# Hand-over between the two graph-attention layers: layer-norm work for early layer-two chunks moved into the layer-one tail, with reordered PE, ACT, DVE and Pool tails and moved waits

A Trainium2 kernel in raw Bass, reviewed for correctness before it was run.

## The reference

~~~python
import numpy as np
import jax
import jax.numpy as jnp
def _softmax(x, axis=-1):
    return jax.nn.softmax(x, axis=axis)
def _gelu(x):
    return jax.nn.gelu(x, approximate=True)
def _silu(x):
    return jax.nn.silu(x)
def _sigmoid(x):
    return jax.nn.sigmoid(x)
def _layernorm(x, axis=-1, eps=1e-05):
    m = jnp.mean(x, axis=axis, keepdims=True)
    v = jnp.var(x, axis=axis, keepdims=True)
    return (x - m) / jnp.sqrt(v + eps)
def _scatter_add(tgt, idx, src, axis=0):
    return tgt.at[idx].add(src)
def _segment_sum(src, seg, n):
    return jax.ops.segment_sum(src, seg, n)
kernel_name = 'mk_adj_seq_d2_adj_r2_edc3fb'
def setup_inputs(seed: int=0):
    np.random.seed(seed)
    _w = jnp.asarray
    def _rec_inputs():
        import jax
        import jax.numpy as jnp
        _gk = jax.random.key(seed)
        x = -0.0002928 + 1 * jax.random.normal(jax.random.fold_in(_gk, 1), (64, 128, 256), jnp.float32)
        _a = jax.random.bernoulli(jax.random.fold_in(_gk, 2), 0.015625, (64, 128, 128))
        _a = jnp.logical_or(_a, jnp.swapaxes(_a, -1, -2))
        _a = jnp.logical_or(_a, jnp.eye(128, dtype=bool))
        _af = _a.astype(jnp.float32)
        adj = _af
        return (x, adj)
    x, adj = _rec_inputs()
    def _L0_gnn_setup():
        import jax, jax.numpy as jnp
        import numpy as np
        import math
        D_MODEL = 256
        NHEAD = 8
        HEAD_DIM = D_MODEL // NHEAD
        LN_EPS = 1e-05
        def _layernorm(x, g, b):
            mu = jnp.mean(x, axis=-1, keepdims=True)
            var = jnp.mean(jnp.square(x - mu), axis=-1, keepdims=True)
            return (x - mu) * jax.lax.rsqrt(var + LN_EPS) * g + b
        key = jax.random.key(seed)
        ks = jax.random.split(key, 12)
        B, N, D = (4, 1024, D_MODEL)
        s = 1.0 / math.sqrt(D)
        inp = {'hidden': jax.random.normal(ks[0], (B, N, D), jnp.float32), 'adjacency': (jax.random.uniform(ks[1], (B, N, N)) > 0.98).astype(jnp.float32), 'Wq': jax.random.normal(ks[2], (D, D), jnp.float32) * s, 'bq': jnp.zeros((D,), jnp.float32), 'Wk': jax.random.normal(ks[3], (D, D), jnp.float32) * s, 'bk': jnp.zeros((D,), jnp.float32), 'Wv': jax.random.normal(ks[4], (D, D), jnp.float32) * s, 'bv': jnp.zeros((D,), jnp.float32), 'Wo': jax.random.normal(ks[5], (D, D), jnp.float32) * s, 'bo': jnp.zeros((D,), jnp.float32), 'g1': jnp.ones((D,), jnp.float32), 'b1': jnp.zeros((D,), jnp.float32), 'g2': jnp.ones((D,), jnp.float32), 'b2': jnp.zeros((D,), jnp.float32), 'Wf1': jax.random.normal(ks[6], (D, 4 * D), jnp.float32) * s, 'bf1': jnp.zeros((4 * D,), jnp.float32), 'Wf2': jax.random.normal(ks[7], (4 * D, D), jnp.float32) * (1.0 / math.sqrt(4 * D)), 'bf2': jnp.zeros((D,), jnp.float32)}
        return inp
    _L0_gnn_all = _L0_gnn_setup()
    _L0_gnn_in = {k: v for k, v in _L0_gnn_all.items() if k in ('Wq', 'bq', 'Wk', 'bk', 'Wv', 'bv', 'Wo', 'bo', 'g1', 'b1', 'g2', 'b2', 'Wf1', 'bf1', 'Wf2', 'bf2')}
    del _L0_gnn_all
    def _L1_gnn_setup():
        import jax, jax.numpy as jnp
        import numpy as np
        EPS = 1e-06
        ALPHA = 0.2
        def layer_norm(x, g, b):
            mu = jnp.mean(x, axis=-1, keepdims=True)
            var = jnp.mean(jnp.square(x - mu), axis=-1, keepdims=True)
            return (x - mu) * jax.lax.rsqrt(var + EPS) * g + b
        def graph_attention(x, bias, W, a_src, a_dst):
            B, N, D = x.shape
            H, Dh = a_src.shape
            h = jnp.einsum('bnd,dhk->bhnk', x, W.reshape(D, H, Dh))
            s = jnp.einsum('bhnk,hk->bhn', h, a_src)
            t = jnp.einsum('bhnk,hk->bhn', h, a_dst)
            e = jax.nn.leaky_relu(s[:, :, :, None] + t[:, :, None, :], ALPHA)
            e = e + bias[:, None, :, :]
            attn = jax.nn.softmax(e, axis=-1)
            out = jnp.einsum('bhij,bhjk->bhik', attn, h)
            return out.transpose(0, 2, 1, 3).reshape(B, N, H * Dh)
        key = jax.random.key(seed)
        ks = jax.random.split(key, 8)
        B, N, D, H = (2, 1024, 256, 8)
        Dh = D // H
        sc = 1.0 / np.sqrt(D)
        return {'x': jax.random.normal(ks[0], (B, N, D), jnp.float32), 'bias': jax.random.normal(ks[1], (B, N, N), jnp.float32), 'W1': jax.random.normal(ks[2], (D, D), jnp.float32) * sc, 'a_src1': jax.random.normal(ks[3], (H, Dh), jnp.float32) * sc, 'a_dst1': jax.random.normal(ks[4], (H, Dh), jnp.float32) * sc, 'g1': jnp.ones((D,), jnp.float32), 'b1': jnp.zeros((D,), jnp.float32), 'W2': jax.random.normal(ks[5], (D, D), jnp.float32) * sc, 'a_src2': jax.random.normal(ks[6], (1, D), jnp.float32) * sc, 'a_dst2': jax.random.normal(ks[7], (1, D), jnp.float32) * sc, 'g2': jnp.ones((D,), jnp.float32), 'b2': jnp.zeros((D,), jnp.float32)}
    _L1_gnn_all = _L1_gnn_setup()
    _L1_gnn_in = {k: v for k, v in _L1_gnn_all.items() if k in ('W1', 'a_src1', 'a_dst1', 'g1', 'b1', 'W2', 'a_src2', 'a_dst2', 'g2', 'b2')}
    del _L1_gnn_all
    return {'x': x, 'adj': adj, 'L0_gnn_Wq': _L0_gnn_in['Wq'], 'L0_gnn_bq': _L0_gnn_in['bq'], 'L0_gnn_Wk': _L0_gnn_in['Wk'], 'L0_gnn_bk': _L0_gnn_in['bk'], 'L0_gnn_Wv': _L0_gnn_in['Wv'], 'L0_gnn_bv': _L0_gnn_in['bv'], 'L0_gnn_Wo': _L0_gnn_in['Wo'], 'L0_gnn_bo': _L0_gnn_in['bo'], 'L0_gnn_g1': _L0_gnn_in['g1'], 'L0_gnn_b1': _L0_gnn_in['b1'], 'L0_gnn_g2': _L0_gnn_in['g2'], 'L0_gnn_b2': _L0_gnn_in['b2'], 'L0_gnn_Wf1': _L0_gnn_in['Wf1'], 'L0_gnn_bf1': _L0_gnn_in['bf1'], 'L0_gnn_Wf2': _L0_gnn_in['Wf2'], 'L0_gnn_bf2': _L0_gnn_in['bf2'], 'L1_gnn_W1': _L1_gnn_in['W1'], 'L1_gnn_a_src1': _L1_gnn_in['a_src1'], 'L1_gnn_a_dst1': _L1_gnn_in['a_dst1'], 'L1_gnn_g1': _L1_gnn_in['g1'], 'L1_gnn_b1': _L1_gnn_in['b1'], 'L1_gnn_W2': _L1_gnn_in['W2'], 'L1_gnn_a_src2': _L1_gnn_in['a_src2'], 'L1_gnn_a_dst2': _L1_gnn_in['a_dst2'], 'L1_gnn_g2': _L1_gnn_in['g2'], 'L1_gnn_b2': _L1_gnn_in['b2']}
def reference(x, adj, L0_gnn_Wq, L0_gnn_bq, L0_gnn_Wk, L0_gnn_bk, L0_gnn_Wv, L0_gnn_bv, L0_gnn_Wo, L0_gnn_bo, L0_gnn_g1, L0_gnn_b1, L0_gnn_g2, L0_gnn_b2, L0_gnn_Wf1, L0_gnn_bf1, L0_gnn_Wf2, L0_gnn_bf2, L1_gnn_W1, L1_gnn_a_src1, L1_gnn_a_dst1, L1_gnn_g1, L1_gnn_b1, L1_gnn_W2, L1_gnn_a_src2, L1_gnn_a_dst2, L1_gnn_g2, L1_gnn_b2):
    import jax
    import jax.numpy as jnp
    def _L0_gnn_ref(hidden, adjacency, Wq, bq, Wk, bk, Wv, bv, Wo, bo, g1, b1, g2, b2, Wf1, bf1, Wf2, bf2):
        import jax, jax.numpy as jnp
        import numpy as np
        import math
        D_MODEL = 256
        NHEAD = 8
        HEAD_DIM = D_MODEL // NHEAD
        LN_EPS = 1e-05
        def _layernorm(x, g, b):
            mu = jnp.mean(x, axis=-1, keepdims=True)
            var = jnp.mean(jnp.square(x - mu), axis=-1, keepdims=True)
            return (x - mu) * jax.lax.rsqrt(var + LN_EPS) * g + b
        B, N, D = hidden.shape
        H, Hd = (NHEAD, HEAD_DIM)
        normed = _layernorm(hidden, g1, b1)
        q = (normed @ Wq + bq).reshape(B, N, H, Hd).transpose(0, 2, 1, 3)
        k = (normed @ Wk + bk).reshape(B, N, H, Hd).transpose(0, 2, 1, 3)
        v = (normed @ Wv + bv).reshape(B, N, H, Hd).transpose(0, 2, 1, 3)
        logits = jnp.einsum('bhnd,bhmd->bhnm', q, k) / math.sqrt(Hd)
        adj = adjacency[:, None, :, :]
        logits = logits + (2.0 * adj - 1.0)
        weights = jax.nn.softmax(logits, axis=-1)
        weights = weights * (0.25 + 0.75 * adj)
        weights = weights / jnp.maximum(weights.sum(axis=-1, keepdims=True), 1e-06)
        attended = jnp.einsum('bhnm,bhmd->bhnd', weights, v)
        attended = attended.transpose(0, 2, 1, 3).reshape(B, N, D)
        hidden = hidden + attended @ Wo + bo
        h2 = _layernorm(hidden, g2, b2)
        ff = jax.nn.gelu(h2 @ Wf1 + bf1, approximate=False) @ Wf2 + bf2
        return hidden + ff
    def _L1_gnn_ref(x, bias, W1, a_src1, a_dst1, g1, b1, W2, a_src2, a_dst2, g2, b2):
        import jax, jax.numpy as jnp
        import numpy as np
        EPS = 1e-06
        ALPHA = 0.2
        def layer_norm(x, g, b):
            mu = jnp.mean(x, axis=-1, keepdims=True)
            var = jnp.mean(jnp.square(x - mu), axis=-1, keepdims=True)
            return (x - mu) * jax.lax.rsqrt(var + EPS) * g + b
        def graph_attention(x, bias, W, a_src, a_dst):
            B, N, D = x.shape
            H, Dh = a_src.shape
            h = jnp.einsum('bnd,dhk->bhnk', x, W.reshape(D, H, Dh))
            s = jnp.einsum('bhnk,hk->bhn', h, a_src)
            t = jnp.einsum('bhnk,hk->bhn', h, a_dst)
            e = jax.nn.leaky_relu(s[:, :, :, None] + t[:, :, None, :], ALPHA)
            e = e + bias[:, None, :, :]
            attn = jax.nn.softmax(e, axis=-1)
            out = jnp.einsum('bhij,bhjk->bhik', attn, h)
            return out.transpose(0, 2, 1, 3).reshape(B, N, H * Dh)
        attn_in = layer_norm(x, g1, b1)
        attn = graph_attention(attn_in, bias, W1, a_src1, a_dst1) + x
        attn_in2 = layer_norm(attn, g2, b2)
        out = graph_attention(attn_in2, bias, W2, a_src2, a_dst2) + attn
        return out
    x = _L0_gnn_ref(x, adj, L0_gnn_Wq, L0_gnn_bq, L0_gnn_Wk, L0_gnn_bk, L0_gnn_Wv, L0_gnn_bv, L0_gnn_Wo, L0_gnn_bo, L0_gnn_g1, L0_gnn_b1, L0_gnn_g2, L0_gnn_b2, L0_gnn_Wf1, L0_gnn_bf1, L0_gnn_Wf2, L0_gnn_bf2)
    x = _L1_gnn_ref(x, adj, L1_gnn_W1, L1_gnn_a_src1, L1_gnn_a_dst1, L1_gnn_g1, L1_gnn_b1, L1_gnn_W2, L1_gnn_a_src2, L1_gnn_a_dst2, L1_gnn_g2, L1_gnn_b2)
    return x
_drawn_inputs = setup_inputs
def setup_inputs(seed=0):
    import zlib
    import numpy as np
    out = dict(_drawn_inputs(seed))
    spreads = {'L0_gnn_bq': (0.0, 0.304),
     'L0_gnn_bk': (0.0, 0.8),
     'L0_gnn_bv': (0.0, 0.1),
     'L0_gnn_bo': (0.0, 0.1),
     'L0_gnn_g1': (1.0, 0.2),
     'L0_gnn_b1': (0.0, 0.1),
     'L0_gnn_g2': (1.0, 0.2),
     'L0_gnn_b2': (0.0, 0.1),
     'L0_gnn_bf1': (0.0, 0.1),
     'L0_gnn_bf2': (0.0, 0.1),
     'L1_gnn_g1': (1.0, 0.2),
     'L1_gnn_b1': (0.0, 0.1),
     'L1_gnn_g2': (1.0, 0.2),
     'L1_gnn_b2': (0.0, 0.1)}
    factors = {'L1_gnn_a_src1': 5.222, 'L1_gnn_a_src2': 3.045}
    for name, (base, spread) in spreads.items():
        noise = np.random.default_rng([zlib.crc32(name.encode()), seed]).standard_normal(out[name].shape)
        drawn = base * np.exp(spread * noise) if base else spread * noise
        out[name] = jnp.asarray(drawn.astype(out[name].dtype))
    for name, factor in factors.items():
        out[name] = (out[name] * factor).astype(out[name].dtype)
    return out
~~~

## The kernel before

This version passed the check below.

Parts that the change does not touch are left out, as marked.

~~~python
from contextlib import ExitStack
import concourse.bass as bass
from concourse import mybir
F32 = mybir.dt.float32
F32R = mybir.dt.float32r
ALU = mybir.AluOpType
ACT = mybir.ActivationFunctionType
AX = mybir.AxisListType.X
P = 128
D = 256
KT = D // P
G = 4
W4 = G * P
H = 8
HD = D // H
HA = HD + 1
FF = 4 * D
FT = FF // P
LOGIT_SCALE = HD ** -0.5
LOG_3_4 = -0.2876820724517809
ROW_LIMIT = 4.6e28
HEAD_GROUPS = ((0, 3), (3, 3), (6, 2))
FACTOR_SHIFT = 40.0
RATIO_LIMIT = 5.5e34
FACTOR_LIMIT = 6.4e17
# ... lines 26 to 29 left out
def build(nc, x, adj, wq, bq, wk, bk, wv, bv, wo, bo, g1, b1, g2, b2, wf1, bf1, wf2, bf2,
          w1, as1, ad1, lg1, lb1, w2, as2, ad2, lg2, lb2, out):
    NG = x.shape[0]
    NC = NG // G
    assert x.shape[1:] == (P, D) and NC >= 4 and NC % 2 == 0
    adj_kept = nc.dram_tensor("adj_kept", [NC, P, G * P], F32, kind="Internal").ap()
    ctx = ExitStack()
    with ctx:
        def sb(name, shape, dt=F32):
            return ctx.enter_context(nc.sbuf_tensor(name, shape, dt))
        def sem(name):
            return ctx.enter_context(nc.semaphore(name))
# ... lines 42 to 78 left out
        REGION = 60 * 1024
# ... lines 80 to 154 left out
        CA, CB, CC, CD = 0, NC, 2 * NC, 3 * NC
        BK = ctx.enter_context(nc.psum_tensor("BK", [P, 8, 512], F32))
        F = [BK[:, 6, :], BK[:, 7, :]]
        LE = BK[:, 0:4, :].rearrange("p r (q n) -> p r q n", n=P)
        O_ps = BK[:, 4, 0:H * HA].rearrange("p (h c) -> p h c", c=HA)
        ROWS_PS = F[1]
# ... lines 161 to 201 left out
        C_START, Y_START = 1, 16
        EPS = {CA: eps_l0, CB: eps_l0, CC: eps_l1, CD: eps_l1}
        def nm_count(c, first):
            return c if first == CA else c - (CC - NC)
        def xs(i, g):
# ... lines 207 to 232 left out
        def _(dve):
            def stats(c, i, g):
                dve.bn_stats(st[:, g, :], xs(i, g)).then_inc(ln_st, 1)
            def aggr(c):
                for g in range(G):
                    dve.bn_aggr(mv[:, g, :], st[:, g, :]).then_inc(ln_mv, 1)
            def normalise(c, i, graphs=range(G)):
                dve.wait_ge(ln_rs, c + 1)
                wait_for(dve, ln_t, c * KT)
                for g in graphs:
                    dve.tensor_scalar(xn[:, g, :], xs(i, g), mv[:, g, 0:1], rstd[:, g:g + 1],
                                      ALU.subtract, ALU.mult).then_inc(ln_xn, 1)
            def ln_lo(c):
                for kt in range(KT):
                    dve.wait_ge(ln_xh, c * KT + kt + 1)
                    dve.tensor_tensor(xl[:, kt, :], F[kt][:], xh[:, kt, :].bitcast(F32), ALU.subtract).then_inc(ln_xl, 1)
            def block_turn(c):
                dve.wait_ge(ln_xn, (c + 1) * G)
                wait_for(dve, ln_ld, (c - CB - 1) * 256)
                blocks = xn[:].rearrange("p g (b n) -> p b g n", n=32)
# ... lines 253 to 283 left out
            for g in range(G):
                stats(0, 0, g)
            dve.wait_ge(ln_st, G)
            aggr(0)
            setup_at["constants"] = steps[0]
            normalise(0, 0)
            dve.wait_ge(w_cols, 16 * len(first_cols))
            dve.wait_ge(w_qkv, 48)
            split("wq", 8)
# ... lines 293 to 304 left out
            def setup_biases():
                dve.wait_ge(w_late, 16 * (len(later_cols) + 2))
                dve.wait_ge(setup_pe, 2)
                done(dve.tensor_tensor(bo_bc[:], BK[:, 5, 0:D], bo_bc[:], ALU.add))
# ... lines 309 to 426 left out
            def a_step(i, half, par):
                first, tail = (isinstance(i, int) and i == n for n in (0, NC))
                for pp in range(2):
# ... lines 430 to 459 left out
                    if pp == 0 and not tail:
                        a_stats(i, half, par, (2, 3))
                        dve.wait_ge(ln_st, (i + CA + 2) * G)
                    if back:
                        a_resid(*((i - 2, 2) if pp == 0 else (i - 1, 0)), s - 2)
# ... lines 465 to 474 left out
            def b_step(i, half, par):
                final = isinstance(i, int) and i == NC - 1
                c = CC if final else CB + 1 if i == 0 else i + CB + 2
                for f in range(FT):
                    if f == 1 and i != NC - 2:
                        dve.wait_ge(ln_st, (c + 1) * G)
                    if f == 6 and i == 0:
                        dve.wait_ge(ln_st, (CB + 3) * G)
                    dve.wait_ge(b_gh, i * FT + f + 1)
                    dve.tensor_tensor(gl[:, f, :], gf[f % 2][:], gh[:, f, :].bitcast(F32), ALU.subtract).then_inc(b_gl, 1)
# ... lines 485 to 502 left out
                    if final and f == 5:
                        dve.wait_ge(b_x, 3 * G)
                        dve.wait_ge(ln_mv, (CC + 1) * G)
                        for g in range(G):
                            stats(CC + 1, 1, g)
                    if final and f == 6:
                        dve.wait_ge(ln_st, (CC + 2) * G)
                        dve.wait_ge(ln_xn, (CC + 1) * G)
                        aggr(CC + 1)
                    if final and f == 7:
                        dve.wait_ge(ln_mv, (CC + 2) * G)
                        for g in range(G):
                            stats(CC + 2, 2, g)
# ... lines 516 to 556 left out
            def far_stats(i):
                c = i + CC + 3
                wraps = isinstance(i, int) and i >= NC - 3
                nxt = i + 3 - NC if wraps else i + 3
                dve.wait_ge(ln_mv, c * G)
                if wraps:
                    dve.wait_ge(c_x, C_START + (nxt + 1) * G)
                for g in range(G):
                    stats(c, nxt, g)
# ... lines 566 to 575 left out
            def c_recip(i, par):
                dve.wait_ge(c_ev, i * len(HEAD_GROUPS) + len(HEAD_GROUPS))
                wait_for(dve, c_att, i * G + C_START)
                dve.reciprocal(crec[:], o_sb[par][:].rearrange("p g (h c) -> p g h c", c=HA)[:, :, :, HD]).then_inc(c_rec, 1)
            def d_bias(i, par):
# ... lines 581 to 588 left out
            def d_scale(i, par):
# ... lines 590 to 592 left out
                for g in range(G):
                    dve.scalar_tensor_tensor(out=pp[0][:, g, :], in0=BK[:, 4 * par + g, 0:P], scalar=f_col[:, g:g + 1], in1=gts(i, g),
                                             op0=ALU.max, op1=ALU.mult).then_inc(d_pp, 1)
            def d_norms(i, half, par, first, last):
                if first == 0:
                    dve.wait_ge(y_out[par], half * 16 + Y_START)
                dve.wait_ge(d_o, i * G + last + 1)
                dve.reciprocal(crec[:, first:last + 1, 0:1], BK[:, 4 * par + first:4 * par + last + 1, D:D + 1]).then_inc(d_rec, 1)
                dve.wait_ge(d_rec, i * 3 + min(first, 2) + 1)
                for g in range(first, last + 1):
                    dve.wait_ge(d_xb, i * G + g + 1)
                    dve.scalar_tensor_tensor(out=y_sb[par][:, g, :], in0=BK[:, 4 * par + g, 0:D], scalar=crec[:, g, 0:1],
                                             in1=xs(i, g), op0=ALU.mult, op1=ALU.add).then_inc(d_y, 1)
            def d_lo(i, par, kt):
                dve.wait_ge(ln_xh, (i + CD) * KT + kt + 1)
                dve.tensor_tensor(xld[par][:, kt, :], ln_bank(i, par, kt), xhd[par][:, kt, :].bitcast(F32), ALU.subtract).then_inc(ln_xl, 1)
            def c1_step(i, half, par):
# ... lines 610 to 617 left out
                if back:
                    c_scale(i - 1, 2)
                    c_scale(i - 1, 3)
                dve.wait_ge(ln_st, (i + CC + 3) * G)
                dve.wait_ge(ln_nm, nm_count(i + CC + 1, CC))
                if back:
                    row_shifts(i)
                aggr(i + CC + 2)
                if back and not (isinstance(i, int) and i == 1):
                    c_recip(i - 2, par)
                if back:
                    c_scale(i - 1, 4)
                    c_scale(i - 1, 5)
                if back:
                    row_limits(i, par)
                if back:
                    c_scale(i - 1, 6)
                    c_scale(i - 1, 7)
                lo_part(i + 1, 1 - par)
                dve.wait_ge(c_bq, i + 1)
                hb_out(i, par, 0)
                far_stats(i)
            chunks(dve, b_step)
            dve.wait_ge(b_x, NG)
            looped(dve, c1_step, tail=4)
            last = (NC - 1) % 2
            hb_out(NC - 1, last, 1)
            for h in range(4):
                c_scale(NC - 1, h)
            c_recip(NC - 2, 1 - last)
            for h in range(4, H):
                c_scale(NC - 1, h)
            d_lo(1, 1, 0)
            d_lo(1, 1, 1)
            c_recip(NC - 1, last)
            def c2_step(i, half, par):
                at = i if isinstance(i, int) else 2
                back, old = at >= 1, at >= 2
                more, ahead, far = (not (isinstance(i, int) and i >= NC - n) for n in (1, 2, 3))
                older = (i - 2, half - 1, par)
                prev = (i - 1, half - (1 - par), 1 - par)
                if ahead:
                    dve.wait_ge(ln_nm, nm_count(i + CD + 1, CD))
                    dve.wait_ge(ln_st, (i + CD + 3) * G)
                if old:
                    d_norms(*older, 2, 3)
                if ahead:
                    aggr(i + CD + 2)
                if far:
                    dve.wait_ge(ln_mv, (i + CD + 3) * G)
                    stats(i + CD + 3, i + 3, 0)
                    stats(i + CD + 3, i + 3, 1)
                if back:
                    d_scale(i - 1, 1 - par)
                if far:
                    stats(i + CD + 3, i + 3, 2)
                    stats(i + CD + 3, i + 3, 3)
                d_bias(i, par)
                if back:
                    d_norms(*prev, 0, 0)
                if more and at >= 1:
                    d_lo(i + 1, 1 - par, 0)
                if i == 0:
                    d_cap(i)
                if back:
                    d_norms(*prev, 1, 1)
                if more and at >= 1:
                    d_lo(i + 1, 1 - par, 1)
            chunks(dve, c2_step)
            d_cap(NC - 1)
            d_norms(NC - 2, NC // 2 - 1, 0, 2, 3)
            d_scale(NC - 1, 1)
            d_norms(NC - 1, NC // 2 - 1, 1, 0, 0)
            d_norms(NC - 1, NC // 2 - 1, 1, 1, 1)
            d_norms(NC - 1, NC // 2 - 1, 1, 2, 3)
        @block.sync
        def _(sp):
            def gate(sem, value):
                if isinstance(value, int) and value <= 0:
                    return
                sp.wait_ge(sem, value)
                sp.sem_inc(sp_gates, 1)
            def kp(w):
                return w.rearrange("(k p) n -> p k n", p=P)
            def load_adj(i, par):
                blocks = adj[bass.ds(i * G, G)].rearrange("g (r p) (c n) -> c p g r n", p=32, n=32)
# ... lines 704 to 709 left out
            def load_a(i, half, par):
# ... lines 711 to 719 left out
                if isinstance(i, int) and i == 1:
                    sp.wait_ge(w_cols, 16 * len(first_cols))
                    for w, name in ((wf1, "wf1"), (wf2, "wf2")):
                        sp.dma_start(stage[name][:], kp(w)).then_inc(w_ff, 16)
# ... lines 724 to 771 left out
        def _(pool):
            pool.sem_inc(c_att, C_START)
            pool.sem_inc(c_x, C_START)
            pool.memset(ident[:], 0.0).then_inc(s_ident, 1)
            pool.memset(neg_half[:], -0.5).then_inc(s_ident, 1)
# ... lines 777 to 782 left out
            for r in range(2):
                pool.memset(v_sb[r][:], 1.0).then_inc(s_clear, 1)
            def add_bias(i, first, bias, signal):
                for g in range(G):
                    if first == CD and g == 2 and i > 1:
                        pool_cap(i - 1)
                    pool.wait_ge(ln_xn, (i + first) * G + G)
                    pool.tensor_tensor(xs(i, g), xs(i, g), bias[:], ALU.add).then_inc(signal, 1)
            def pool_cap(i):
                pool.wait_ge(d_ex, i * 3 + 1)
                pool.tensor_scalar(b_row[:], b_row[:], ROW_LIMIT, None, ALU.min).then_inc(d_cp, 1)
            def setup_gain(name, gain_at):
                w = stage[name]
                pool.wait_ge(w_late, 16 * (len(later_cols) + 2))
                pool.tensor_tensor(scaled[name][:], w[:],
                                   cols[:, gain_at:gain_at + KT].unsqueeze(2).to_broadcast([P, KT, w.shape[2]]),
                                   ALU.mult).then_inc(setup_pool, 1)
            def setup_lo(name, from_stage, hi_step):
                hi, lo = whl[name]
                n_out = stage[name].shape[2]
                pool.wait_ge(setup_act, hi_step)
                pool.tensor_tensor(lo[:, :, 0:n_out], (stage if from_stage else scaled)[name][:],
                                   hi[:, :, 0:n_out].bitcast(F32), ALU.subtract).then_inc(setup_pool, 1)
            def rstd_of(c, eps):
                pool.wait_ge(ln_mv, c * G + G)
                pool.tensor_tensor(ve[:], mv[:, :, 1], eps[:], ALU.add).then_inc(ln_ve, 1)
                pool.wait_ge(ln_ve, c + 1)
                pool.tensor_tensor(rstd[:], ve[:], neg_half[:], ALU.pow).then_inc(ln_rs, 1)
            def neg_mean_of(c, first):
                pool.wait_ge(ln_rs, c + 1)
                pool.tensor_tensor(ve[:], mv[:, :, 0], rstd[:], ALU.mult).then_inc(ln_mr, 1)
                pool.wait_ge(ln_mr, nm_count(c, first))
                pool.tensor_tensor(neg_mr[:], zero_g[:], ve[:], ALU.subtract).then_inc(ln_nm, 1)
                pool.wait_ge(ln_nm, nm_count(c, first))
            rstd_of(0, EPS[CA])
            for first, last in ((CA, NC - 1), (CB, NC - 1), (CC, NC - 1), (CD, NC - 1)):
                def norms(i, half, par, first=first):
                    final = isinstance(i, int) and i == NC - 1
                    if first == CC:
                        add_bias(i, CC, c1_bc, c_xb)
                        if not (isinstance(i, int) and i < 2):
                            residual_share(i - 2, par)
                    if first == CB:
                        add_bias(i, CB, bf2_bc, b_xb)
                    if first == CA and not (isinstance(i, int) and i == 0):
                        add_bias(i, CA, bo_bc, a_xb)
                    if first == CD:
                        add_bias(i, CD, c2_bc, d_xb)
                        if not (isinstance(i, int) and i >= NC - 2):
                            pool.wait_ge(ln_xn, (i + CD + 2) * G)
                            rstd_of(i + CD + 2, EPS[CD])
                            neg_mean_of(i + CD + 2, CD)
                    elif first == CC:
                        pool.wait_ge(ln_xn, (i + CC + 2) * G)
                        rstd_of(i + CC + 2, EPS[CC])
                        neg_mean_of(i + CC + 2, CC)
                    elif first == CB:
                        for c in ((CB + 1, CB + 2) if i == 0 else () if i == NC - 2 else (CC,) if i == NC - 1 else (i + CB + 2,)):
                            pool.wait_ge(ln_xn, c * G)
                            rstd_of(c, EPS[CC if c == CC else CB])
                    else:
                        pool.wait_ge(ln_xn, (i + first + 1) * G)
                        rstd_of(i + first + 1, EPS[first + NC] if final else EPS[first])
                        neg_mean_of(i + first + 1, first)
                    if first == CA and isinstance(i, int) and i == 0:
                        pool.wait_ge(w_ff, 32)
                        setup_gain("wf1", 10)
                        pool.wait_ge(setup_dve, setup_at["biases"])
                        add_bias(0, CA, bo_bc, a_xb)
                    if first == CA and isinstance(i, int) and i == 1:
                        setup_lo("wf1", False, 1)
# ... lines 854 to 863 left out
                def residual_share(i, par):
                    for g in range(G):
                        pool.wait_ge(c_rec, i + 1)
                        wait_for(pool, c_x, i * G + C_START)
                        pool.tensor_tensor(atc[:, g, :].rearrange("p (h d) -> p h d", d=HD),
                                           o_sb[par][:, g, :].rearrange("p (h c) -> p h c", c=HA)[:, :, 0:HD],
                                           crec[:, g, :].unsqueeze(2).to_broadcast([P, H, HD]), ALU.mult).then_inc(c_att, 1)
                def residual_sum(i):
                    for g in range(G):
                        pool.wait_ge(c_xb, i * G + g + 1)
                        pool.wait_ge(c_att, i * G + g + 1 + C_START)
                        pool.tensor_tensor(xs(i, g), atc[:, g, :], xs(i, g), ALU.add).then_inc(c_x, 1)
                if first == CB:
                    pool.wait_ge(a_x, NG)
                    pool.memset(sd[:], 0.0).then_inc(d_clear, 1)
                    for r in range(2):
                        pool.memset(hc[r][:, :, D:D + 1], 1.0).then_inc(d_clear, 1)
                if first == CC:
                    pool.wait_ge(setup_dve, setup_at["all"])
                    pool.wait_ge(ln_xn, (CC + 1) * G)
                    rstd_of(CC + 1, EPS[CC])
                    neg_mean_of(CC + 1, CC)
                (looped if first == CC else chunks)(pool, norms)
                if first == CC:
                    residual_share(NC - 2, NC % 2)
                    residual_sum(NC - 2)
                    residual_share(NC - 1, (NC - 1) % 2)
                    residual_sum(NC - 1)
        @block.scalar
        def _(act):
            def load_columns(vectors, signal):
                for vec, at in vectors:
                    n = vec.shape[0] // P
                    with nc.allow_non_contiguous_dma("a vector as columns"):
                        act.dma_start(cols[:, at:at + n], vec.rearrange("(k p) -> p k", p=P)).then_inc(signal, 16)
            load_columns(first_cols, w_cols)
            for dst, r in ((bo_bc, bo), (bf2_bc, bf2)):
                act.dma_start(dst[:], r.partition_broadcast(P)).then_inc(w_late, 16)
            load_columns(later_cols, w_late)
            def setup_hi(name, from_stage, after_pool):
                act.wait_ge(setup_pool, after_pool)
                act.wait_ge(w_ff, 32)
                act.activation(whl[name][0][:, :, 0:stage[name].shape[2]], (stage if from_stage else scaled)[name][:],
                               ACT.Copy).then_inc(setup_act, 1)
            def ln_hi(c):
                for kt in range(KT):
                    act.wait_ge(ln_t, c * KT + kt + 1)
                    act.activation(xh[:, kt, :], F[kt][:], ACT.Copy).then_inc(ln_xh, 1)
# ... lines 912 to 937 left out
            def a_att_copy(s):
                act.wait_ge(a_at, s + 1)
                wait_for(act, a_wo, s)
                act.activation(att_t[:], AT_ps, ACT.Copy).then_inc(a_ac, 1)
            def normalise(i, first, graphs):
                if isinstance(i, int) and i == NC - 1:
                    if first == CD:
                        return
                    nxt = 0
                else:
                    nxt = i + 1
                c = i + first + 1
                act.wait_ge(ln_nm, nm_count(c, first))
                act.wait_ge(ln_t, c * KT)
                for g in graphs:
                    act.activation(xn[:, g, :], xs(nxt, g), ACT.Identity, scale=rstd[:, g:g + 1],
                                   bias=neg_mr[:, g:g + 1]).then_inc(ln_xn, 1)
            def a_step(i, half, par):
                first, tail = (isinstance(i, int) and i == n for n in (0, NC))
# ... lines 957 to 1073 left out
            def d_hi(i, par, kt):
                act.wait_ge(ln_t, (i + CD) * KT + kt + 1)
                act.activation(xhd[par][:, kt, :], ln_bank(i, par, kt), ACT.Copy).then_inc(ln_xh, 1)
            def d_h_out(i, par, g):
# ... lines 1078 to 1083 left out
            def d_exps(i, par):
                for n, (dst, at, scale) in enumerate(((b_row, 0, 0.8), (e_row, P, 1.0), (f_row, P, 0.2))):
                    act.wait_ge(d_tb, i + 1)
                    wait_for(act, d_ft, i)
                    act.activation(dst[:], T_ps[par][:, at:at + P], ACT.Exp, bias=turn_bias[:, n:n + 1], scale=scale).then_inc(d_ex, 1)
            def d_f_out(i, par):
                act.wait_ge(d_ft, i + 1)
                wait_for(act, d_pp, i * G)
                act.activation(f_col[:], FC_ps[par], ACT.Copy).then_inc(d_fc, 1)
            def bq_out(i, par):
                act.wait_ge(r_t, i + 1)
                wait_for(act, c_o, (i - 1) * H)
                row = ROWS_PS[:].rearrange("p (g c) -> p g c", c=P)[:, :, 8:8 + H]
                act.activation(bq_sb[par][:], row, ACT.Copy).then_inc(c_bq, 1)
                act.activation(hb_view(par)[:, :, :, HD], row, ACT.Copy).then_inc(c_one, 1)
            def c_out_copy(i, par, k):
                first, heads = HEAD_GROUPS[k]
                if k == 0:
                    wait_for(act, c_att, (i - 1) * G + C_START)
                act.wait_ge(c_o, i * H + first + heads)
                act.activation(o_sb[par][:, :, first * HA:(first + heads) * HA],
                               BK[:, 4 + (par + k) % 2, 0:G * heads * HA].rearrange("p (g c) -> p g c", g=G), ACT.Copy).then_inc(c_ev, 1)
            act.activation(warm[:], zero_g[:], ACT.Gelu)
            act.wait_ge(a_x, NG)
            for r in range(2):
                act.wait_ge(adj_st[r], NC // 2 * 16)
            chunks(act, b_step)
            looped(act, c1_step)
            last = (NC - 1) % 2
            c_out_copy(NC - 2, 1 - last, 1)
            c_out_copy(NC - 2, 1 - last, 2)
            normalise(0, CD, range(G))
            c_out_copy(NC - 1, last, 0)
            d_hi(1, 1, 0)
            d_hi(1, 1, 1)
            c_out_copy(NC - 1, last, 1)
            c_out_copy(NC - 1, last, 2)
            act.wait_ge(d_clear, 3)
            def c2_step(i, half, par):
                back = not (isinstance(i, int) and i == 0)
                more = back and not (isinstance(i, int) and i == NC - 1)
                if back:
                    normalise(i, CD, (0, 1))
                d_h_out(i, par, 0)
                if back:
                    normalise(i, CD, (2,))
                d_h_out(i, par, 1)
                d_columns(i, par, 0)
                if back:
                    d_f_out(i - 1, 1 - par)
                    normalise(i, CD, (3,))
                d_h_out(i, par, 2)
                d_columns(i, par, 1)
                d_h_out(i, par, 3)
                if more:
                    d_hi(i + 1, 1 - par, 0)
                    d_hi(i + 1, 1 - par, 1)
# ... lines 1141 to 1144 left out
        def _(pe):
            def three(dst, w_hi, w_lo, m_hi, m_lo, start, stop):
                pe.matmul(dst, w_hi, m_hi, start=start, stop=False)
                pe.matmul(dst, w_hi, m_lo, start=False, stop=False)
                return pe.matmul(dst, w_lo, m_hi, start=False, stop=stop)
            def wide(dst, name, at):
                hi, lo = whl[name]
                for kt in range(KT):
                    r = three(dst, hi[:, kt, at:at + P], lo[:, kt, at:at + P], xh[:, kt, :], xl[:, kt, :], kt == 0, kt == KT - 1)
                return r
            def tall(dst, name, g, start, par=0):
                hi, lo = whl[name]
                for kt in range(KT):
# ... lines 1158 to 1160 left out
                    r = pe.matmul(dst, xhd[par][:, kt, n], lo[:, kt, :], start=False, stop=(kt == KT - 1), skip_group_check=True)
                return r
            def ln_turn(c, banks=F):
                pe.wait_ge(ln_xn, c * G + G)
                for kt in range(KT):
                    for g in range(G):
                        r = pe.transpose(banks[kt][:, g * P:(g + 1) * P], xn[:, g, kt * P:(kt + 1) * P], ident[:])
                    r.then_inc(ln_t, 1)
            def bias_column(dst, w, m, b_at):
                for kt in range(KT):
                    r = pe.matmul(dst, w[:, kt, m:m + P], cols[:, b_at + kt:b_at + kt + 1],
                                  start=(kt == 0), stop=(kt == KT - 1), skip_group_check=True)
                return r
            def setup_projections():
                pe.wait_ge(w_cols, 16 * len(first_cols))
                pe.wait_ge(w_qkv, 48)
                for n, name in enumerate(("wq", "wk", "wv")):
# ... lines 1178 to 1185 left out
            def setup_biases():
                pe.wait_ge(setup_dve, setup_at["wide"])
                pe.wait_ge(w_out, 16)
                pe.wait_ge(w_ff, 32)
                pe.wait_ge(w_late, 16 * (len(later_cols) + 2))
                broadcast_row(BK[:, 5, 0:D], bv_wide, "wo")
                for m in range(FT):
# ... lines 1193 to 1347 left out
            def d_ln_turn(i, par, kt):
                pe.wait_ge(ln_xn, (i + CD) * G + G)
                pe.wait_ge(ln_xl, (i + CD) * KT)
                for g in range(G):
                    r = pe.transpose(ln_bank(i, par, kt)[:, g * P:(g + 1) * P], xn[:, g, kt * P:(kt + 1) * P], ident[:])
# ... lines 1353 to 1359 left out
            def row_turn(i, par):
# ... lines 1361 to 1363 left out
                r.then_inc(r_t, 1)
            def ratios(i, par, t):
                pe.wait_ge(r_inv[t], i + 1)
                wait_for(pe, c_pp, i * H + 4 * t)
# ... lines 1368 to 1372 left out
                m.then_inc(r_q, 1)
            def c_av(i, par, h):
                k = h // 3
                first, heads = HEAD_GROUPS[k]
# ... lines 1377 to 1380 left out
                if h == first:
                    wait_for(pe, c_ev, i * len(HEAD_GROUPS) + (k - 1))
                for g in range(G):
                    at = (g * heads + h - first) * HA
                    for c in range(4):
                        rows = slice(c * HD, (c + 1) * HD)
                        r = pe.matmul(BK[rows, 4 + (par + k) % 2, at:at + HA], pp[h][:, g, rows],
                                      hb[par][:, (g * H + h) * HA:(g * H + h + 1) * HA],
                                      start=True, stop=True, tile_position=(0, c * HD))
# ... lines 1390 to 1394 left out
            def c1_step(i, half, par):
                back = not (isinstance(i, int) and i == 0)
                far = back and not (isinstance(i, int) and i == 1)
                if back:
                    pe.wait_ge(ln_xl, (i + CC) * KT + 2)
                    ratios(i - 1, 1 - par, 0)
                    pe.wait_ge(c_hb, i * 2)
                    c_st(i, 0, par)
                    c_st(i, 1, par)
                if far:
                    for h in range(4, H):
                        c_av(i - 2, par, h)
                if back:
                    ratios(i - 1, 1 - par, 1)
                c_h_out(0, par)
                c_h_out(1, par)
                if back:
                    c1_turn(i + 1)
                else:
                    pe.wait_ge(b_x, NG)
                row_turn(i, par)
                if back:
                    for h in range(4):
                        c_av(i - 1, 1 - par, h)
                pe.wait_ge(c_one, i + 1)
                c_h_out(2, par)
                c_h_out(3, par)
            pe.wait_ge(a_x, NG)
            pe.wait_ge(setup_act, 2)
            pe.wait_ge(setup_pool, 3)
            chunks(pe, b_step)
            pe.wait_ge(setup_act, 4)
            pe.wait_ge(setup_pool, 7)
            looped(pe, c1_step)
            last = (NC - 1) % 2
            pe.wait_ge(ln_xl, (CD + 1) * KT)
            ratios(NC - 1, last, 0)
            for h in range(4, H):
                c_av(NC - 2, 1 - last, h)
            ratios(NC - 1, last, 1)
            for h in range(4):
                c_av(NC - 1, last, h)
            pe.wait_ge(c_hb, NC * 2)
            d_ln_turn(1, 1, 0)
            d_ln_turn(1, 1, 1)
            for h in range(4, H):
                c_av(NC - 1, last, h)
            def d_h_hi(i, par, g):
                hi, lo = whl["w2"]
                dst, n = BK[:, 4 * par + g, 0:D + 2], slice(g * P, (g + 1) * P)
                pe.wait_ge(ln_xh, (i + CD) * KT + KT)
                wait_for(pe, d_y, (i - 2) * G + (g + 1))
                for kt in range(KT):
                    pe.matmul(dst, xhd[par][:, kt, n], hi[:, kt, :], start=(kt == 0), stop=False)
                    pe.matmul(dst, xhd[par][:, kt, n], lo[:, kt, :], start=False, stop=False)
            def d_h_lo(i, par, g):
                hi = whl["w2"][0]
                dst, n = BK[:, 4 * par + g, 0:D + 2], slice(g * P, (g + 1) * P)
                for kt in range(KT):
                    pe.wait_ge(ln_xl, (i + CD) * KT + kt + 1)
                    r = pe.matmul(dst, xld[par][:, kt, n], hi[:, kt, :], start=False, stop=(kt == KT - 1))
                r.then_inc(d_h, 1)
            def d_h_pair(i, par, g):
                d_h_hi(i, par, g)
                d_h_hi(i, par, g + 1)
                d_h_lo(i, par, g)
                d_h_lo(i, par, g + 1)
            def d_turn(i, par):
                pe.wait_ge(d_sd, i * 2 + 2)
                pe.wait_ge(d_hc, i * G + 3)
                for k in range(2):
                    r = pe.transpose(T_ps[par][:, k * P:(k + 1) * P], sd[:, k, :], ident[:])
                r.then_inc(d_t, 1)
            def d_outer(i, par):
                pe.wait_ge(d_cp, i + 1)
                pe.wait_ge(d_ex, i * 3 + 3)
                pe.wait_ge(d_hc, i * G + G)
                if not (isinstance(i, int) and i == NC - 1):
                    pe.wait_ge(ln_xl, (i + CD + 1) * KT + KT)
                for g in range(G):
                    row = slice(g * 32, g * 32 + 1)
                    r = pe.matmul(BK[:, 4 * par + g, 0:P], e_row[row, :], b_row[row, :], start=True, stop=True, tile_position=(g * 32, 0))
                r.then_inc(d_q, 1)
                pe.matmul(FC_ps[par], f_row[:], ident[:, 0:P:32], start=True, stop=True).then_inc(d_ft, 1)
            def d_av(i, par, g):
                pe.wait_ge(d_pp, i * G + g + 1)
                pe.matmul(BK[:, 4 * par + g, 0:D + 1], pp[0][:, g, :], hc[par][:, g, :], start=True, stop=True).then_inc(d_o, 1)
            def c2_step(i, half, par):
                back = not (isinstance(i, int) and i == 0)
                more = back and not (isinstance(i, int) and i == NC - 1)
                d_h_pair(i, par, 0)
                if back:
                    d_outer(i - 1, 1 - par)
                d_h_pair(i, par, 2)
                if back:
                    d_av(i - 1, 1 - par, 0)
                d_turn(i, par)
                if more:
                    d_ln_turn(i + 1, 1 - par, 0)
                    d_ln_turn(i + 1, 1 - par, 1)
                if back:
                    for g in range(1, G):
                        d_av(i - 1, 1 - par, g)
            pe.wait_ge(c_pp, NC * H)
            pe.wait_ge(c_ev, NC * len(HEAD_GROUPS))
            pe.wait_ge(d_clear, 3)
            chunks(pe, c2_step)
            d_outer(NC - 1, last)
            for g in range(G):
                d_av(NC - 1, last, g)
_INS = ['x', 'adj', 'L0_gnn_Wq', 'L0_gnn_bq', 'L0_gnn_Wk', 'L0_gnn_bk', 'L0_gnn_Wv', 'L0_gnn_bv', 'L0_gnn_Wo', 'L0_gnn_bo',
        'L0_gnn_g1', 'L0_gnn_b1', 'L0_gnn_g2', 'L0_gnn_b2', 'L0_gnn_Wf1', 'L0_gnn_bf1', 'L0_gnn_Wf2', 'L0_gnn_bf2',
        'L1_gnn_W1', 'L1_gnn_a_src1', 'L1_gnn_a_dst1', 'L1_gnn_g1', 'L1_gnn_b1',
        'L1_gnn_W2', 'L1_gnn_a_src2', 'L1_gnn_a_dst2', 'L1_gnn_g2', 'L1_gnn_b2']
def kernel(**inputs):
    import numpy as _np
    import concourse.bacc as _bacc
    from concourse import mybir as _mybir
    from concourse.bass_utils import run_bass_kernel_spmd as _run
    nc = _bacc.Bacc("TRN2", target_bir_lowering=False, num_devices=1)
    arrays, args = {}, []
    for name in _INS:
        a = _np.ascontiguousarray(inputs[name])
        arrays[f"in_{name}_dram"] = a
        args.append(nc.dram_tensor(f"in_{name}_dram", a.shape, _mybir.dt.from_np(a.dtype), kind="ExternalInput").ap())
    args.append(nc.dram_tensor("out_0_dram", inputs["x"].shape, _mybir.dt.float32, kind="ExternalOutput").ap())
    build(nc, *args)
    r = _run(nc, [arrays], core_ids=[0])
    return r.results[0]["out_0_dram"]
~~~

## The change

The change overlaps the end of the first graph-attention layer with the start of the second. Chunk 2's mean, variance and scale, chunk 3's statistics and chunk 0's bias add are pulled from the first layer-two step into the layer-one tail. ACT normalises chunk 1 earlier, and PE transposes it before the last attention products. PE no longer waits for the last layer-one output copies before chunk 0, only before chunk 1, and DVE gets an explicit wait before it reuses `crec`.

~~~diff
--- before.py
+++ after.py
@@ -643,37 +643,45 @@
             last = (NC - 1) % 2
             hb_out(NC - 1, last, 1)
             for h in range(4):
                 c_scale(NC - 1, h)
+            dve.wait_ge(ln_nm, nm_count(CD + 1, CD))
+            dve.wait_ge(ln_st, (CD + 3) * G)
+            aggr(CD + 2)
             c_recip(NC - 2, 1 - last)
             for h in range(4, H):
                 c_scale(NC - 1, h)
             d_lo(1, 1, 0)
             d_lo(1, 1, 1)
+            dve.wait_ge(ln_mv, (CD + 3) * G)
+            for g in range(G):
+                stats(CD + 3, 3, g)
             c_recip(NC - 1, last)
             def c2_step(i, half, par):
                 at = i if isinstance(i, int) else 2
                 back, old = at >= 1, at >= 2
                 more, ahead, far = (not (isinstance(i, int) and i >= NC - n) for n in (1, 2, 3))
                 older = (i - 2, half - 1, par)
                 prev = (i - 1, half - (1 - par), 1 - par)
-                if ahead:
+                if ahead and i > 0:
                     dve.wait_ge(ln_nm, nm_count(i + CD + 1, CD))
                     dve.wait_ge(ln_st, (i + CD + 3) * G)
                 if old:
                     d_norms(*older, 2, 3)
-                if ahead:
+                if ahead and i > 0:
                     aggr(i + CD + 2)
-                if far:
+                if far and i > 0:
                     dve.wait_ge(ln_mv, (i + CD + 3) * G)
                     stats(i + CD + 3, i + 3, 0)
                     stats(i + CD + 3, i + 3, 1)
                 if back:
                     d_scale(i - 1, 1 - par)
-                if far:
+                if far and i > 0:
                     stats(i + CD + 3, i + 3, 2)
                     stats(i + CD + 3, i + 3, 3)
                 d_bias(i, par)
+                if at == 1:
+                    dve.wait_ge(c_att, NC * G + C_START)
                 if back:
                     d_norms(*prev, 0, 0)
                 if more and at >= 1:
                     d_lo(i + 1, 1 - par, 0)
@@ -817,8 +825,10 @@
             rstd_of(0, EPS[CA])
             for first, last in ((CA, NC - 1), (CB, NC - 1), (CC, NC - 1), (CD, NC - 1)):
                 def norms(i, half, par, first=first):
                     final = isinstance(i, int) and i == NC - 1
+                    if first == CD and i == 0:
+                        return
                     if first == CC:
                         add_bias(i, CC, c1_bc, c_xb)
                         if not (isinstance(i, int) and i < 2):
                             residual_share(i - 2, par)
@@ -886,8 +896,12 @@
                 (looped if first == CC else chunks)(pool, norms)
                 if first == CC:
                     residual_share(NC - 2, NC % 2)
                     residual_sum(NC - 2)
+                    add_bias(0, CD, c2_bc, d_xb)
+                    pool.wait_ge(ln_xn, (CD + 2) * G)
+                    rstd_of(CD + 2, EPS[CD])
+                    neg_mean_of(CD + 2, CD)
                     residual_share(NC - 1, (NC - 1) % 2)
                     residual_sum(NC - 1)
         @block.scalar
         def _(act):
@@ -1109,14 +1123,14 @@
                 act.wait_ge(adj_st[r], NC // 2 * 16)
             chunks(act, b_step)
             looped(act, c1_step)
             last = (NC - 1) % 2
+            normalise(0, CD, range(G))
             c_out_copy(NC - 2, 1 - last, 1)
             c_out_copy(NC - 2, 1 - last, 2)
-            normalise(0, CD, range(G))
-            c_out_copy(NC - 1, last, 0)
             d_hi(1, 1, 0)
             d_hi(1, 1, 1)
+            c_out_copy(NC - 1, last, 0)
             c_out_copy(NC - 1, last, 1)
             c_out_copy(NC - 1, last, 2)
             act.wait_ge(d_clear, 3)
             def c2_step(i, half, par):
@@ -1426,19 +1440,17 @@
             pe.wait_ge(setup_act, 4)
             pe.wait_ge(setup_pool, 7)
             looped(pe, c1_step)
             last = (NC - 1) % 2
+            for h in range(4, H):
+                c_av(NC - 2, 1 - last, h)
             pe.wait_ge(ln_xl, (CD + 1) * KT)
             ratios(NC - 1, last, 0)
-            for h in range(4, H):
-                c_av(NC - 2, 1 - last, h)
-            ratios(NC - 1, last, 1)
-            for h in range(4):
-                c_av(NC - 1, last, h)
             pe.wait_ge(c_hb, NC * 2)
             d_ln_turn(1, 1, 0)
             d_ln_turn(1, 1, 1)
-            for h in range(4, H):
+            ratios(NC - 1, last, 1)
+            for h in range(H):
                 c_av(NC - 1, last, h)
             def d_h_hi(i, par, g):
                 hi, lo = whl["w2"]
                 dst, n = BK[:, 4 * par + g, 0:D + 2], slice(g * P, (g + 1) * P)
@@ -1481,8 +1493,10 @@
                 pe.matmul(BK[:, 4 * par + g, 0:D + 1], pp[0][:, g, :], hc[par][:, g, :], start=True, stop=True).then_inc(d_o, 1)
             def c2_step(i, half, par):
                 back = not (isinstance(i, int) and i == 0)
                 more = back and not (isinstance(i, int) and i == NC - 1)
+                if i == 1:
+                    pe.wait_ge(c_ev, NC * len(HEAD_GROUPS))
                 d_h_pair(i, par, 0)
                 if back:
                     d_outer(i - 1, 1 - par)
                 d_h_pair(i, par, 2)
@@ -1495,9 +1509,8 @@
                 if back:
                     for g in range(1, G):
                         d_av(i - 1, 1 - par, g)
             pe.wait_ge(c_pp, NC * H)
-            pe.wait_ge(c_ev, NC * len(HEAD_GROUPS))
             pe.wait_ge(d_clear, 3)
             chunks(pe, c2_step)
             d_outer(NC - 1, last)
             for g in range(G):
~~~

## The check

The check is the build for the chip, then a run in the instruction-level simulator with its race detector on. The run must end, and the outputs must be finite and agree with the reference within bounds. The ways it can end:

A. it passes
B. a data race: two accesses to the same memory (SBUF, PSUM or DRAM) that nothing orders, a PSUM bank conflict among them
C. a semaphore race: a wait that different increments can meet, or an increment or clear that is not ordered with a wait and can change what the wait sees
D. deadlock or hang: instructions wait on each other for ever, whether the build finds the cycle, the simulator stops, or the run times out
E. NaN or inf turns up in an output or on the way
F. wrong values: finite, but they differ from the reference by more than the check allows
G. a read of memory that was never written or still holds another tile's data, or an access out of bounds
H. the build refuses the kernel: no space, an operand or instruction that the hardware rules do not allow, or a check of the builder such as low-precision accumulation
I. the chip stops the program with an error

## The review, before the run

`NC`=16, `G`=4, `CD`=48 and `last`=1 throughout.

**Layer-norm counts.**
- After `c1_step(15)`, `aggr(49)` and `stats(50)` are done, so `ln_mv`=200 and `ln_st`=204.
- The tail waits `ln_nm` >= 33, which Pool's `norms(15)` supplies, and `ln_st` >= 204. `aggr(50)` then brings `ln_mv` to 204. The `ln_nm` wait also covers Pool's last reads of `mv` for c=49.
- `stats(51, 3)` follows the wait for 204, so `st` is free, and `ln_st` becomes 208. Step 1 waits for exactly 208.
- The guards `i > 0` and the early `return` remove the old copies, so nothing is counted twice. `d_xb` still receives four for chunk 0.
- A bare `i > 1` already stands in `add_bias`, so the comparison style is not new.

**Pool tail.** `add_bias(0, CD)` needs `ln_xn` 196, which is chunk 0 normalised. `rstd_of(50)` needs `ln_xn` 200 (ACT has finished with `rstd` and `neg_mr`) and `ln_mv` 204. `neg_mean_of(50)` gives `ln_nm` 34, which step 1 expects.

**Deadlock.**
- ACT's early `normalise(0, CD)` needs `ln_nm` 33. That needs `residual_share(13)`, hence `c_rec` 14 and `c_ev` 42, all produced inside `c1_step(15)`.
- PE's `c_av(14, 4..7)` needs only `c_pp` from that step and `c_ev` 43.
- `d_ln_turn(1,1)` needs `ln_xn` 200 and `c_hb` 32. DVE issues that `hb_out` first in its tail.
- `ratios(15,1)` needs `c_pp` 124, from `c_scale(15,0..3)`, which stand before DVE's new wait.
- `c_recip(14)` needs `c_ev` 45, and ACT reaches that before `d_hi`.
- `d_hi` needs the transposes, which now precede `c_av(15)`. `c_recip(15)` needs `c_ev` 48 and `c_att` 61. No cycle remains.

**PSUM.** The Trainium skill's PSUM page says engines must be kept apart by bank and quadrant.
- `c_av(15)` uses banks 5, 4, 5 and waits `c_ev` 44, 45, 46, so each bank is evacuated first.
- `ln_bank` is not shown. In the old order `d_ln_turn(1,1)` ran while `c_scale(15,4..7)` could read banks 0–3 and `c_out_copy(15,0)` could read bank 5, and bank 4 held the output of `c_av(15,3)`, not yet copied. That leaves 6 and 7, whose last readers are the `hb_out` calls covered by `c_hb` 32. `bq_out` is covered by `c_one`.
- `d_h_pair(0,0,·)` writes banks 0–3, guarded by the kept `c_pp` 128. It does not need `c_ev`.
- `d_turn(0)` waits `d_sd`, and ACT produces that after its last `c_out_copy`.
- Chunk 1 writes banks 4–7. Banks 4–5 follow the new `c_ev` 48 wait. Banks 6–7 follow `ln_xl` 100, taken in the first pair.

**SBUF reuse.**
- `xn` is rewritten after `ln_t` 98. `xhd[1]` and `xld[1]` are rewritten after PE has passed `c_h_out(15)`, through `ln_t` and `ln_xh`.
- `xs(0)` is read by `d_norms` only after `d_xb`. `xs(3)` is ordered as before, through Pool's `ln_nm` 33.
- `xs(15)` is next read in step 12, after a later Pool signal.
- `crec` is the real new hazard. `ln_nm` 34 and `d_xb` no longer imply that `residual_share(15)` has finished. `dve.wait_ge(c_att, NC * G + C_START)` waits for 65, the final value (1 + 64), before the first `d_norms` write.

**Numerics.** The arithmetic and its order per element are unchanged.

**Least trusted place.** `y_sb[0]` is first written in step 1 behind `c_att` 65. That covers `o_sb` and `crec`, but not `residual_sum(15)`, which still reads `atc`. If the omitted layout lays `y_sb` over `atc`, this is a race. Nothing shown says so. `hc` and `sd` are cleared before layer one, which suggests that these two layer-two buffers do not share layer-one space.

Chances: A 84%, B 8%, C 1%, D 3%, E 0.5%, F 1.5%, G 0.5%, H 1%, I 0.5%.

Forecast: A

## The result

The version passed the check. It also gave the right result on a Trainium2 chip.

## An earlier try

An earlier version of this change failed with a data race:

~~~text
RaceCondition: Single-core race (core 0)
READ(mv) without proper synchronization with prior op WRITE(mv) which is DVE instruction #1587, but this READ is only synchronized with DVE instructions through #1583.
Prior Instruction I-3157 : DVE BNStatsAggregate wait:S[ln_st]>=208 out=[dt.float32@mv_set:[[8, 128], [1, 2]]] in=[dt.float32@st_set:[[24, 128], [1, 6]]]  update:S[ln_mv]++1
Current Instruction I-5401 :  PL TensorTensor wait:S[ln_mv]>=200 out=[dt.float32@ve_set:[[4, 128], [1, 4]]] in=[dt.float32@mv_set+1:[[8, 128], [2, 4]], dt.float32@eps_l1_set:[[4, 128], [1, 4]]] op=AluOpType.add  update:S[ln_ve]++1
~~~

From that version to this one:

~~~diff
--- before.py
+++ after.py
@@ -673,18 +673,20 @@
                     dve.wait_ge(ln_mv, (i + CD + 3) * G)
                     stats(i + CD + 3, i + 3, 0)
                     stats(i + CD + 3, i + 3, 1)
                 if back:
                     d_scale(i - 1, 1 - par)
                 if far and i > 0:
                     stats(i + CD + 3, i + 3, 2)
                     stats(i + CD + 3, i + 3, 3)
                 d_bias(i, par)
+                if at == 1:
+                    dve.wait_ge(c_att, NC * G + C_START)
                 if back:
                     d_norms(*prev, 0, 0)
                 if more and at >= 1:
                     d_lo(i + 1, 1 - par, 0)
                 if i == 0:
                     d_cap(i)
                 if back:
                     d_norms(*prev, 1, 1)
                 if more and at >= 1:
@@ -818,27 +820,29 @@
                 pool.wait_ge(ln_rs, c + 1)
                 pool.tensor_tensor(ve[:], mv[:, :, 0], rstd[:], ALU.mult).then_inc(ln_mr, 1)
                 pool.wait_ge(ln_mr, nm_count(c, first))
                 pool.tensor_tensor(neg_mr[:], zero_g[:], ve[:], ALU.subtract).then_inc(ln_nm, 1)
                 pool.wait_ge(ln_nm, nm_count(c, first))
             rstd_of(0, EPS[CA])
             for first, last in ((CA, NC - 1), (CB, NC - 1), (CC, NC - 1), (CD, NC - 1)):
                 def norms(i, half, par, first=first):
                     final = isinstance(i, int) and i == NC - 1
+                    if first == CD and i == 0:
+                        return
                     if first == CC:
                         add_bias(i, CC, c1_bc, c_xb)
                         if not (isinstance(i, int) and i < 2):
                             residual_share(i - 2, par)
                     if first == CB:
                         add_bias(i, CB, bf2_bc, b_xb)
                     if first == CA and not (isinstance(i, int) and i == 0):
                         add_bias(i, CA, bo_bc, a_xb)
-                    if first == CD and i > 0:
+                    if first == CD:
                         add_bias(i, CD, c2_bc, d_xb)
                         if not (isinstance(i, int) and i >= NC - 2):
                             pool.wait_ge(ln_xn, (i + CD + 2) * G)
                             rstd_of(i + CD + 2, EPS[CD])
                             neg_mean_of(i + CD + 2, CD)
                     elif first == CC:
                         pool.wait_ge(ln_xn, (i + CC + 2) * G)
                         rstd_of(i + CC + 2, EPS[CC])
                         neg_mean_of(i + CC + 2, CC)
~~~

## Which parts matter

Each of these was run through the same check:

- the change without its part at lines 647 to 652 (from `c_recip(NC - 2, 1 - last)`) of the kernel before: deadlocked ("DeadlockException: Deadlock detected! / simulate(): machine quiescent with 13 timeline(s) still parked — deadlock: /   core 0 I-18091: parked on DeviceAcquire { device: Engine { engine: PE, component: WAIT_STAGE }, role: OTHER, parts: DeviceParts { mask: 65535, mode: 0 } }")
- the change without its part at lines 672 to 676 (from `if far:`) of the kernel before: failed with a data race ("RaceCondition: Single-core race (core 0) / WRITE(st) without proper synchronization with prior op WRITE(st) which is DVE instruction #1581, but this WRITE is only synchronized with DVE instructions through #1576. / Prior Instruction I-3144 : DVE BNStats out=[dt.float32@st_set+12:[[24, 128], [1, 6]]] in=[dt.float32@x_all_set+3584:[[16384, 128], [1, 256]]]  update:S[ln_st]++1")
- the change without its part at lines 1440 to 1499 (from `for h in range(4, H):`) of the kernel before: deadlocked ("DeadlockException: Deadlock detected! / simulate(): machine quiescent with 43 timeline(s) still parked — deadlock: /   core 0 I-17855: parked on DeviceAcquire { device: Engine { engine: PE, component: WAIT_STAGE }, role: OTHER, parts: DeviceParts { mask: 65535, mode: 0 } }")

## Why

`NC` is 16, `G` 4 and `CD` 48. Three pieces of work left the first layer-two trip (`c2_step(0)` on DVE, `norms` on Pool) for the tail, and each old copy had to go exactly once.

**`mv`, the place the earlier try got wrong.** The tail's `aggr(CD + 2)` takes `ln_mv` to 204 behind `ln_nm` 33. Pool reads `mv` for layer-norm 50 in `rstd_of(CD + 2, ...)` and `neg_mean_of(CD + 2, CD)`, and the latter raises `ln_nm` to 34. Step 1's `aggr(51)` waits for that 34.

The earlier try wrote `if first == CD and i > 0:`. Trip 0 therefore fell past the two `elif` branches into the `else` and called `rstd_of(49, ...)`. The message fits this: the read waits `ln_mv` 200 = 49*4+4 with `eps_l1`, and the write waits `ln_st` 208 = (1+48+3)*4, which is step 1's `aggr(51)`. DVE already had its 34, so nothing held that write back. The `return` at the top of `norms` removes the stray read.

**`st`.** The tail's `stats(CD + 3, 3, g)` stands behind `ln_mv` 204, and `aggr(51)` waits for `ln_st` 208. Reverting lines 672 to 676 makes step 0 write graphs 2 and 3 again. The reported prior write is `st_set+12`, which is g=2, from `x_all_set+3584`, graph 14 = chunk 3. No wait for it stands between the two writes, although both are on DVE.

**Pool's tail.** Pool's `rstd_of(CD + 2, ...)` stands before `residual_share(NC - 1, ...)` and waits `ln_mv` 204. Without the tail `aggr`, the next one on DVE is in step 1, behind `dve.wait_ge(ln_nm, ...)` for 34. Pool raises 34 only after its own wait. Each then waits for the other, which fits the deadlock shown.

**PE's order.** Without lines 1440 to 1499, `ratios(NC - 1, last, 1)` and `c_av(15, 0..3)` are issued nowhere. ACT's `c_out_copy(NC - 1, last, 1)` needs `c_o` 126, while heads 4 to 7 alone give at most 124, taking one increment per head. The restored `c_ev` 48 wait, later on PE, cannot be met either. Where PE parks first lies in lines left out.

**Banks 4 and 5.** `c_out_copy(15, ...)` reads banks 5, 4, 5. Chunk 0's `d_h_pair` writes banks 0 to 3. Chunk 1 writes 4 to 7 and now waits in `if i == 1:` for `c_ev` 48.

**`crec`.** `ln_nm` 34 used to follow `residual_share(15)` and now precedes it. `dve.wait_ge(c_att, NC * G + C_START)` waits for 65 = 64+1, the final count, before `d_norms` overwrites `crec`.

**Not settled.** The `c_att` wait and the moved `c_ev` wait were each left out only together with lines that failed for another reason. Dropping either alone is not run, so whether each is needed is not shown. The `c_ev` wait may already be implied: PE's `d_turn(0)`, before step 1, waits for `d_sd` and `d_hc`, whose producers stand in lines left out. The banks of `ln_bank` and `T_ps` are left out, so the pass itself vouches for them.

## On a chip

The version gave the right result on a Trainium2 chip, but how many chip runs were made is not shown. The moved `c_ev` wait guards against what the Trainium skill's PSUM page describes: two engines on one bank and quadrant at once raise an error and corrupt data, and this depends on their overlap in time. That no overlap is possible rests on the semaphore waits in the code and on the clean race detector, not on one good run.

## The review in hindsight

The forecast was right. A sound step was tracing what `ln_nm` 34 and `d_xb` had covered before Pool's tail was reordered: the review says they "no longer imply that `residual_share(15)` has finished" and closes this with the `c_att` 65 wait. The `ln_mv`, `ln_st` and `ln_nm` counts (204, 208, 34) agree with the code, and 208 also appears in the earlier try's message.

The most error-prone line got one sentence: "the early `return` remove the old copies, so nothing is counted twice". That is correct. It does not say why a `return` is used rather than an `i > 0` guard on the branch, which would send trip 0 into the final `else`. The earlier try failed exactly there.

The least trusted place, `y_sb` laid over `atc`, was a guess about a layout in omitted lines. The clean run reports no such race. The bank argument for `d_ln_turn` and the claim about `d_turn` also rested on omitted lines, and the review marked only the first as not shown.

## What to carry to other kernels

When work moves from a loop's first trip into the code before the loop, check that every old copy is removed on every engine. Trace where the skipped trip goes in an `if`/`elif`/`else` chain, because a guard on one branch can drop it into the `else`.

A duplicate write on DVE, as here, is still a race to the detector when neither a wait that covers the first write nor an explicit drain stands between the two. When a signal is moved earlier, list all the buffers its old position protected and check that some wait still protects each one.
